# A change to a kernel

A Trainium2 kernel in raw Bass. Each change is traced through the code before it is run; then its result is given, and at the end why.

## The inputs

From the reference program:

~~~python
kernel_name = 'mk_adaln_ffn_d2_seqx_r8_ae1ce8'
~~~

The reference program's inputs, by name, type and shape:

~~~text
x: float32 [64, 32, 512]
cond_128: float32 [64, 128]
fside_S_0: float32 [32]
L0_cond_W0: float32 [128, 128]
L0_cond_b0: float32 [128]
L0_cond_W1: float32 [128, 128]
L0_cond_b1: float32 [128]
L0_cond_W2: float32 [128, 8]
L0_cond_b2: float32 [8]
L0_cond_weight: float32 [8, 32, 32, 1]
L0_cond_bias_k: float32 [8, 32]
L0_ffn_gate_q: int32 [1376, 512]
L0_ffn_gate_scale: float32 [1376]
L0_ffn_gate_A: float32 [512, 32]
L0_ffn_gate_B: float32 [32, 1376]
L0_ffn_up_q: int32 [1376, 512]
L0_ffn_up_scale: float32 [1376]
L0_ffn_up_A: float32 [512, 32]
L0_ffn_up_B: float32 [32, 1376]
L0_ffn_down_q: int32 [512, 1376]
L0_ffn_down_scale: float32 [512]
L0_ffn_down_A: float32 [1376, 32]
L0_ffn_down_B: float32 [32, 512]
L1_cond_weight: float32 [32, 8, 9]
L1_cond_c_weight: float32 [32, 128]
L1_ffn_weight: float32 [512, 512]
~~~

## The kernel

This version passes the check below. Parts that the changes do not touch are left out, as marked.

~~~python
from contextlib import ExitStack
from concourse import mybir
F32 = mybir.dt.float32
F32R = mybir.dt.float32r
BF16 = mybir.dt.bfloat16
I32 = mybir.dt.int32
ACT = mybir.ActivationFunctionType
ALU = mybir.AluOpType
AX_X = mybir.AxisListType.X
P = 128
B, S, H = 64, 32, 512
TOKENS = B * S
I = 1376
R = 32
EXPERTS = 8
TAPS, PAD = 9, 4
CONV_GROUPS = 4
Q_ZERO, Q_STEP, LR_SCALE = 7.5, 0.005, 0.02
FP8_MAX, AMAX_MIN = 448.0, 1e-12
HC = H // P
IC = -(-I // P)
GROUPS = TOKENS // P
GB = P // S
TILE = 512
TILES = TOKENS // TILE
TG = TILE // P
PHASES = H // P
SHIFTS = 3
CG = S // CONV_GROUPS
STEPS = (1,) + (2,) * (GROUPS // 2 - 1) + (1,)
RING = 8
OUTS = 4
WARM = (4, 2, 1, 6, 1, 2)
LRC = R * I // P
MIX_BANK, BIAS_BANK = 5, 4
FIRST_BANK = (6, 3, 7, MIX_BANK)
EARLY = 6
XT = 8
CONV_BANKS = 4
CONV_AFTER = (3, 3, 2, 8)
LATE = GROUPS - TG
LOADS = ((8, 11), (11, 13), (13, 14), (14, 15))
CONV_FROM = tuple(sum(CONV_AFTER[:j]) for j in range(TG))
XMAX, WMAX = GROUPS, GROUPS + 2
W_SPREAD = 5
W_EACH = 3
W_STEPS = 4
ROUND_SCALE, ROUND_MIN = 2.0 ** 20, 1.5 * 2.0 ** 14
COND_WIDTHS = (B, P, P, EXPERTS, 1, 1, EXPERTS)
COND_AT = tuple(sum(COND_WIDTHS[:n]) for n in range(len(COND_WIDTHS)))
COND_COLS = sum(COND_WIDTHS)
OB = P // S
def width(ic):
    return min(P, I - ic * P)
def build(nc, x, cond_pack, cond_w, bias_k, gate_q, up_q, gate_s, up_s,
          lr_a, lr_b, down_q, down_s, down_a, down_b, conv_w, ctx_w, fside, ffn_w,
          batch_mask, ident_in, sel_in, turned, bias_row, lr_b_rows, out):
    with ExitStack() as ctx:
        def sb(name, shape, dt, stack=ctx):
            return stack.enter_context(nc.sbuf_tensor(name, shape, dt))
        def sem(name):
            return ctx.enter_context(nc.semaphore(name))
        ps = ctx.enter_context(nc.psum_tensor("ps", [P, 8, 512], F32))
        x_nat = sb("x_nat", [P, GROUPS, H], F32)
        conv_wt = sb("conv_wt", [P, SHIFTS, P], F32)
        ctx_rhs = sb("ctx_rhs", [P, GB, S], F32R)
        ctx_pick = sb("ctx_pick", [P, GROUPS], F32R)
        mix_kept = sb("mix_kept", [P, H], F32)
        diag = sb("diag", [P, P], F32)
# ... lines 70 to 82 left out
        agg_b = sb("agg_b", [P, TOKENS], F32)
        mix = sb("mix", [P, GROUPS, P], F32)
        a_buf = sb("a_buf", [P, 2, TILE], F32)
        b_buf = sb("b_buf", [P, 2, TILE], F32)
# ... lines 87 to 111 left out
        stage_sel = sb("stage_sel", [P, P], F32, early)
        stage_mask = sb("stage_mask", [P, GB + GROUPS], F32, early)
        stage_side = sb("stage_side", [P, S], F32, early)
        stage_ctx_w = sb("stage_ctx_w", [P, S], F32, early)
        used = 4 * (COND_COLS + 2 * B + 3 * EXPERTS + B + 6 + S + S // OB * P + TILE + HC * 2 * R + P
                    + GB + GROUPS + S + S)
        pad_h = sb("pad_h", [P, (4 * IC * TILE - used) // 4 + 32], F32, early)
        stage_lr_b = sb("stage_lr_b", [P, 2, LRC], F32, early)
# ... lines 120 to 139 left out
        def plain(ap):
            return ap.bitcast(F32)
# ... lines 142 to 200 left out
        x2_ready, x2_last = sem("x2_ready"), sem("x2_last")
        stored, stored_late = sem("stored"), [sem(f"stored_late{j}") for j in range(TG)]
        xt_in = [sem(f"xt_in{n}") for n in range(XT)]
        xt_zero = sem("xt_zero")
        conv_mm, z_ready = sem("conv_mm"), sem("z_ready")
        amax_ready = sem("amax_ready")
        wmax, w_diag, w_row_mm, w_steps = sem("wmax"), sem("w_diag"), sem("w_row_mm"), sem("w_steps")
        xmax, x_diag, x_row_mm, x_steps = sem("xmax"), sem("x_diag"), sem("x_row_mm"), sem("x_steps")
# ... lines 209 to 218 left out
        def slot_width(n):
            kind, ic = slots[n]
            return H if kind == "down" else HC * width(ic)
        def slot(n):
            return x_nat[:, GROUPS - RING + n % RING, 0:slot_width(n)].bitcast(I32)
        def slot_dram(n):
            kind, ic = slots[n]
            a = {"gate": gate_q, "up": up_q, "down": down_q}[kind]
            return a[:, H * ic:H * ic + slot_width(n)]
        def slot_weights(n):
            kind, ic = slots[n]
            w = {"gate": gate_w[:], "up": up_w[:], "down": down_w[:].rearrange("p c n -> p (c n)")}[kind]
            return w[:, H * ic:H * ic + slot_width(n)]
        def bank(ic, n):
            return 4 * (ic % 2) + n
# ... lines 234 to 238 left out
        def by_chunk(ap, k):
            return ap[:, 0:k * H].rearrange("p (c q) -> p c q", c=HC)
        def fused(g):
            return g % 4 != 3
        def evicted_before(g, by_act):
            return sum(fused(e) == by_act for e in range(g))
        def wait_evicted(engine, g):
            if fused(g):
                engine.wait_ge(o_act, evicted_before(g + 1, True))
            else:
                engine.wait_ge(o_dve, evicted_before(g + 1, False))
        def wait_o_free(engine, n, g):
            if n >= OUTS and g == steps[n][0]:
                engine.wait_ge(out_done[n % OUTS], 16 * (n // OUTS))
        def o_rows(n, g):
            j = g - steps[n][0]
            return o_buf[:, n % OUTS, j * H:(j + 1) * H]
        def x_tile(dram, t):
            return dram[t * TILE:(t + 1) * TILE, :].rearrange("(g p) h -> p g h", p=P)
        def mix_cells(src, q, b, g0, g1):
            cells = src[q * S:(q + 1) * S, :].rearrange("p (o g b) -> p b g o", g=GROUPS, b=GB)[:, b, g0:g1]
            blocks = mix[b * S:(b + 1) * S, g0:g1, b * S:(b + 1) * S].rearrange("p g (o q) -> p q g o", q=OB)[:, q]
            return blocks, cells
# ... lines 262 to 264 left out
        def _(sp):
# ... lines 266 to 270 left out
            def load_slot(n):
                if n >= RING:
                    sp.wait_ge(q_ready, n - RING + 1)
                sp.dma_start(slot(n), slot_dram(n)).then_inc(q_in[n % RING], 16)
# ... lines 275 to 309 left out
            def store(g):
                if g == GROUPS - 1:
                    sp.wait_ge(x2_last, 1)
                else:
                    sp.wait_ge(x2_ready, g + 1)
                sp.dma_start(turned[g], x_nat[:, g, :]).then_inc(stored if g < LATE else stored_late[g - LATE], 16)
# ... lines 316 to 335 left out
            for j in range(TG):
                for g in range(*LOADS[j]):
                    load(g)
                store(LATE + j)
            for g in range(LOADS[-1][1], GROUPS):
                load(g)
            for n, (g, k) in enumerate(steps):
# ... lines 343 to 348 left out
                sp.wait_ge(out_done[n], 16 * len(range(n, len(steps), OUTS)))
        @block.tensor
        def _(pe):
            mm = nc.tensor.matmul
            def keep_clock(n):
                for _ in range(n):
                    mm(ps[:, 7, :], warm_ones[:, 0:P], warm_ones[:], start=True, stop=True)
            pe.wait_ge(const_set, 2)
            keep_clock(WARM[0])
            pe.wait_ge(cond_in, 16)
            mm(ps[:, 0, 0:B], w0_sb, cond_sb, start=True, stop=True).then_inc(h0_mm, 1)
            keep_clock(WARM[1])
            pe.wait_ge(h0_act, 1)
            mm(ps[:, 1, 0:B], w1_sb, h0[:], start=True, stop=True).then_inc(h1_mm, 1)
            keep_clock(WARM[2])
            pe.wait_ge(h1_act, 1)
            mm(ps[0:B, 2, 0:EXPERTS], h1[:], w2_sb, start=True, stop=True).then_inc(logit_mm, 1)
            keep_clock(WARM[3])
            pe.wait_ge(soft, 4)
            pe.wait_ge(lr_in, 2 * 16)
            nc.tensor.transpose(ps[0:EXPERTS, 3, 0:B], att[:], ident[0:B, 0:B]).then_inc(att_tr, 1)
            pe.wait_ge(att_ready, 1)
            pe.wait_ge(mixw_in, 2 * 16)
            for o in range(S // OB):
                last = mm(ps[:, MIX_BANK, o * B:(o + 1) * B], cond_w_sb[:, o, :], att_t[:], start=True, stop=True)
            last.then_inc(mix_mm, 1)
            keep_clock(WARM[4])
            pe.wait_ge(att_ready, 2)
            mm(ps[:, BIAS_BANK, :], ones[0:EXPERTS, :], att_bias[:].rearrange("k b s -> k (b s)"),
               start=True, stop=True).then_inc(aggb_mm, 1)
            mm(ps[0:B, 2, 0:S], att_t[:], bias_k_sb[:], start=True, stop=True).then_inc(row_mm, 1)
            def condition(t):
                pe.wait_ge(x_in[t], 16)
                for c in range(HC):
                    to = FIRST_BANK[c] if t == 0 else c
                    if to == MIX_BANK:
                        pe.wait_ge(mix_saved, 1)
                    for g in range(t * TG, (t + 1) * TG):
                        last = mm(ps[:, to, (g % TG) * P:(g % TG + 1) * P], x_nat[:, g, c * P:(c + 1) * P],
                                  mix[:, g, :], start=True, stop=True)
                    last.then_inc(cond_mm, 1)
            def down_repeat(t):
                pe.wait_ge(pd_hi_ready, t + 1)
                pe.wait_ge(pd_lo_ready, t + 1)
                mm(ps[:, 7, :], sel[:], pd[:], start=True, stop=True).then_inc(seld_mm, 1)
            def down_low_rank(t, j):
                if j == 0:
                    pe.wait_ge(t4d_hi_ready, t + 1)
                    pe.wait_ge(t4d_lo_ready, t + 1)
                mm(ps[:, 6 + j % 2, :], t4d[:, j * P:(j + 1) * P], down_b4[:],
                   start=True, stop=True).then_inc(down_l_mm, 1)
            def down(t, j):
                if j == 0:
                    pe.wait_ge(u_ready, t * IC + IC - 1)
                    if t == 0:
                        pe.wait_ge(down_ready, 1)
                if j >= 2:
                    pe.wait_ge(y_ready, t * TG + j - 1)
                for ic in range(IC):
                    k = width(ic)
                    if j == 0:
                        pe.wait_ge(h_lo_ready, t * IC + ic + 1)
                        if t == 0:
                            pe.wait_ge(q_ready, 2 * IC + ic + 1)
                    if j == 1 and ic == 3:
                        down_repeat(t)
                    if j == 1 and ic == 8:
                        down_low_rank(t, 0)
                    for part in (h_hi, h_lo):
                        first, end = ic == 0 and part is h_hi, ic == IC - 1 and part is h_lo
                        if j == 0:
                            low = mm(ps[0:2 * R, 6, :], down_a_w[0:k, ic].rearrange("p m r -> p (m r)"),
                                     part[0:k, ic, :], start=first, stop=end)
                        last = mm(ps[:, 4 + j % 2, :], part[0:k, ic, j * P:(j + 1) * P], down_w[0:k, ic, :],
                                  start=first, stop=end)
                if j == 0:
                    low.then_inc(pd_mm, 1)
                last.then_inc(down_mm, 1)
                if j > 0:
                    down_low_rank(t, j)
            def quantised_chunk(t, ic, m, c):
                if t == 0 and c == 0:
                    pe.wait_ge(q_ready, 2 * ic + m + 1)
                w = (gate_w, up_w)[m]
                k = width(ic)
                for part in (x1_hi, x1_lo):
                    last = mm(ps[0:k, bank(ic, 2 * m), :], w[:, H * ic + c * k:H * ic + (c + 1) * k],
                              part[:, c, :], start=c == 0 and part is x1_hi, stop=c == HC - 1 and part is x1_lo)
                if c == HC - 1:
                    last.then_inc(q_mm, 1)
            def quantised(t, ic, m):
                for c in range(HC):
                    quantised_chunk(t, ic, m, c)
            def low_rank(t, ic, m):
                mm(ps[0:width(ic), bank(ic, 2 * m + 1), :], lr_b4[:, m, ic * P:ic * P + width(ic)], t4[m],
                   start=True, stop=True).then_inc(l_mm, 1)
            def spread(diagonal, to, mm_sem):
                pe.wait_ge(diagonal, 1)
                mm(ps[:, to, 0:P], ones[:], diag[:], start=True, stop=True).then_inc(mm_sem, 1)
            def convolve(g):
                pe.wait_ge(xt_in[g % XT], 16 * (g // XT + 1))
                if g == 0:
                    pe.wait_ge(conv_in, 4 * 16)
                    pe.wait_ge(ctx_ready, 2)
                    pe.wait_ge(u_ready, TILES * IC)
                if g >= CONV_BANKS:
                    pe.wait_ge(z_ready, g - CONV_BANKS + 1)
                    pe.wait_ge(amax_ready, g - CONV_BANKS + 1)
                to = ps[:, g % CONV_BANKS, :]
                for b in range(GB):
                    for k in range(SHIFTS):
                        mm(to[:, b * P:(b + 1) * P], xt[g % XT][:, b, k:k + P], conv_wt[:, k],
                           start=b == 0 and k == 0, stop=False)
                mm(to.rearrange("p (b f o) -> p b f o", b=GB, f=PHASES), ctx_pick[:, g:g + 1].to_broadcast([P, P]),
                   ctx_rhs[:].unsqueeze(2).to_broadcast([P, GB, PHASES, S]),
                   start=False, stop=True).then_inc(conv_mm, 1)
            keep_clock(WARM[5])
            pe.wait_ge(mix_ready, 2)
            condition(0)
            def context():
                pe.wait_ge(conv_in, 4 * 16)
                for m in range(2):
                    last = mm(ps[m * B:(m + 1) * B, 3, 0:S], cond_sb, stage_ctx_w[:], start=True, stop=True)
                last.then_inc(ctx_mm, 1)
            for t in range(TILES):
                if t == 0:
                    pe.wait_ge(lra_ready, 1)
                    pe.wait_ge(aggb_ready, 1)
                    pe.wait_ge(row_ready, 1)
                for c in range(HC):
                    pe.wait_ge(x1_hi_ready, t * HC + c + 1)
                    pe.wait_ge(x1_lo_ready, t * HC + c + 1)
                    for part in (x1_hi, x1_lo):
                        last = mm(ps[:, bank(0, 1), :], lr_a_w[:, c].rearrange("p m v r -> p (m v r)"),
                                  part[:, c, :], start=c == 0 and part is x1_hi,
                                  stop=c == HC - 1 and part is x1_lo)
                    if c == HC - 1:
                        last.then_inc(p_mm, 1)
                    if t == 0:
                        quantised_chunk(0, 0, 0, c)
                        quantised_chunk(0, 0, 1, c)
                        quantised_chunk(0, 1, 0, c)
                if t == 0:
                    quantised(0, 1, 1)
                    context()
                else:
                    quantised(t, 0, 0)
                    quantised(t, 0, 1)
                pe.wait_ge(p_hi_ready, 2 * (t + 1))
                pe.wait_ge(p_lo_ready, 2 * (t + 1))
                if t > 0:
                    pe.wait_ge(y_ready, t * TG)
                for m in range(2):
                    mm(ps[:, bank(1, 2 * m + 1), :], sel[:], pa[m], start=True, stop=True).then_inc(sel_mm, 1)
                if t == 0:
                    pe.wait_ge(ag_ready, 1)
                    quantised(0, 2, 0)
                    pe.wait_ge(lrb_laid, 2 * 16)
                for m in range(2):
                    if t > 0:
                        quantised(t, 1, m)
                    pe.wait_ge(t4_hi_ready, 2 * t + m + 1)
                    pe.wait_ge(t4_lo_ready, 2 * t + m + 1)
                    if t == 0 and m == 1:
                        pe.wait_ge(ctx_sum, 1)
                    low_rank(t, 0, m)
                low_rank(t, 1, 0)
                low_rank(t, 1, 1)
                for ic in range(2, IC):
                    for m in range(2):
                        pe.wait_ge((g_ready, u_ready)[m], t * IC + ic - 1)
                        if t == TILES - 1 and ic == W_SPREAD and m == 0:
                            spread(w_diag, bank(ic, 1), w_row_mm)
                        if t > 0 or ic > 2 or m > 0:
                            quantised(t, ic, m)
                        if t == TILES - 1 and ic == W_SPREAD and m == 0:
                            pe.wait_ge(w_steps, 1)
                        low_rank(t, ic, m)
                for j in range(TG):
                    down(t, j)
                    if t + 1 < TILES and j == TG - 2:
                        if t == 0:
                            pe.wait_ge(mix_rest, OB * GB)
                        condition(t + 1)
                    if t == TILES - 1:
                        for n in range(CONV_AFTER[j]):
                            convolve(CONV_FROM[j] + n)
            spread(x_diag, 6, x_row_mm)
            pe.wait_ge(wq_step, W_STEPS * HC)
            def add_input(g):
                if g >= 8:
                    wait_evicted(pe, g - 8)
                mm(ps[:, g % 8, :], diag[:], x_nat[:, g, :], start=True, stop=False)
            pe.wait_ge(x_scale_ready, 6)
            pe.wait_ge(x2_ready, GROUPS - 1)
            pe.wait_ge(x2_last, 1)
            if fused(0):
                add_input(0)
            for n, (g0, k) in enumerate(steps):
                pe.wait_ge(q_fp8_ready, n + 1)
                for g in range(g0, g0 + k):
                    if not fused(g) and g >= 8:
                        wait_evicted(pe, g - 8)
                    for c in range(HC):
                        last = mm(ps[:, g % 8, :], by_chunk(q_fp8[:, n % 2], k)[:, c, (g - g0) * P:(g - g0 + 1) * P],
                                  ffn_q[:, c * H:(c + 1) * H], start=c == 0 and not fused(g), stop=c == HC - 1)
                    last.then_inc(ffn_mm, 1)
                for g in range(g0 + k, min(g0 + k + 2, GROUPS)):
                    if n + 1 < len(steps) and g < steps[n + 1][0] + steps[n + 1][1] and fused(g):
                        add_input(g)
        @block.scalar
        def _(act):
            copy, activation = ACT.Copy, nc.scalar.activation
            def load_table(n, func):
                activation(stat[:, 3 + n:4 + n], ones[0:B, 0:1], func)
            act.wait_ge(const_set, 1)
            load_table(0, ACT.Gelu)
            act.wait_ge(cond_in, 16)
            act.wait_ge(h0_mm, 1)
            activation(h0[:], ps[:, 0, 0:B], ACT.Gelu, bias=b0_sb).then_inc(h0_act, 1)
            act.wait_ge(h1_mm, 1)
            activation(h1[:], ps[:, 1, 0:B], ACT.Gelu, bias=b1_sb).then_inc(h1_act, 1)
            load_table(1, ACT.Exp)
            act.wait_ge(soft, 2)
            activation(probs[:], logits[:], ACT.Exp, bias=stat[:, 0:1], accum_out=stat[:, 1:2]).then_inc(exp_done, 1)
            load_table(2, ACT.Silu)
            act.wait_ge(lr_in, 2 * 16)
            activation(lr_a_w[:, :, :, 0, :], stage_lr_a[:], copy).then_inc(lra_hi, 1)
            act.wait_ge(lrb_in, 16)
            activation(lr_b_parts[:, :, 0, :], stage_lr_b[:], copy).then_inc(lrb_hi, 1)
            act.wait_ge(mix_mm, 1)
            act.wait_ge(mix_zero, 1)
            for q in range(2, OB):
                for b in range(GB):
                    last = activation(*mix_cells(ps[:, MIX_BANK, :], q, b, 0, TG), copy)
            last.then_inc(mix_ready, 1)
            def split_high(t, c):
                act.wait_ge(xs_ready, t * HC + c + 1)
                activation(x1_hi[:, c, :], split_buf[c], copy).then_inc(x1_hi_ready, 1)
            def split_mixed(t):
                for c in range(HC):
                    split_high(t, c)
            def x_a_high(t):
                act.wait_ge(p_mm, t + 1)
                for m, rows in enumerate(high_rows):
                    activation(pa[m][rows], ps[rows, bank(0, 1), :], copy, scale=LR_SCALE).then_inc(p_hi_ready, 1)
            act.wait_ge(aggb_mm, 1)
            activation(agg_b[:, 0:TILE], ps[:, BIAS_BANK, :], copy).then_inc(aggb_ready, 1)
            act.wait_ge(mix_ready, 2)
            activation(mix_kept[:], ps[:, MIX_BANK, :], copy).then_inc(mix_saved, 1)
            split_mixed(0)
            act.wait_ge(sel_w_in, 16)
            activation(sel[:], stage_sel[:], copy)
            x_a_high(0)
            def spread_rest(q):
                act.wait_ge(mix_saved, 1)
                for b in range(GB):
                    activation(*mix_cells(mix_kept[:], q, b, TG, GROUPS), copy).then_inc(mix_rest, 1)
            def down_weights_high():
                act.wait_ge(down_in, 3 * 16)
                activation(down_a_w[:, :, 0, :], stage_down_a[:], copy).then_inc(down_hi, 1)
                activation(down_b4[:], stage_down_b[:], copy).then_inc(down_hi, 1)
            def repeated_high(t):
                for m in range(2):
                    act.wait_ge(sel_mm, 2 * t + m + 1)
                    activation(t4[m], ps[:, bank(1, 2 * m + 1), :], copy).then_inc(t4_hi_ready, 1)
            def convolution_high():
                act.wait_ge(conv_in, 4 * 16)
                activation(ctx_pick[:], stage_mask[:, GB:], copy).then_inc(ctx_ready, 1)
                act.wait_ge(ctx_full, 1)
                activation(ctx_rhs[:].rearrange("p b o -> p (b o)"), y_buf[:, 1, 0:P], copy).then_inc(ctx_hi, 1)
            def down_parts_high(t):
                act.wait_ge(pd_mm, t + 1)
                activation(pd[0:2 * R, :], ps[0:2 * R, 6, :], copy, scale=LR_SCALE).then_inc(pd_hi_ready, 1)
            def down_high(t):
                act.wait_ge(seld_mm, t + 1)
                activation(t4d[:], ps[:, 7, :], copy).then_inc(t4d_hi_ready, 1)
            def h_high(t, ic):
                n = t * IC + ic
                act.wait_ge(h_ready, n + 1)
                k = width(ic)
                activation(h_hi[0:k, ic, :], a_buf[0:k, ic % 2, :], copy).then_inc(h_hi_ready, 1)
            def conv_evict(g):
                act.wait_ge(conv_mm, g + 1)
                if g == 0:
                    act.wait_ge(q_mm, 2 * TILES * IC)
                activation(t_t[:, :, g * P:(g + 1) * P].rearrange("p f (b o) -> p b f o", b=GB),
                           ps[:, g % CONV_BANKS, :].rearrange("p (b f o) -> p b f o", b=GB, f=PHASES),
                           copy).then_inc(z_ready, 1)
            for t in range(TILES):
                if t > 0:
                    x_a_high(t)
                else:
                    act.wait_ge(scale_ready, 2)
                for ic in range(IC):
                    n = t * IC + ic
                    k = width(ic)
                    act.wait_ge(q_mm, 2 * n + 1)
                    if ic >= 2:
                        act.wait_ge(h_lo_ready, n - 1)
                    activation(a_buf[0:k, ic % 2, :], ps[0:k, bank(ic, 0), :], copy,
                               scale=gate_sc[0:k, ic:ic + 1]).then_inc(ag_ready, 1)
                    act.wait_ge(q_mm, 2 * n + 2)
                    activation(b_buf[0:k, ic % 2, :], ps[0:k, bank(ic, 2), :], copy,
                               scale=up_sc[0:k, ic:ic + 1]).then_inc(au_ready, 1)
                    if ic == 0:
                        repeated_high(t)
                    if t == 0 and ic == 2:
                        down_weights_high()
                    if ic >= 1:
                        h_high(t, ic - 1)
                    if ic == 3 and t == 0:
                        convolution_high()
                    act.wait_ge(g_ready, n + 1)
                    activation(a_buf[0:k, ic % 2, :], a_buf[0:k, ic % 2, :], ACT.Silu).then_inc(silu_ready, 1)
                    if t == 0 and 4 <= ic < 4 + OB:
                        spread_rest(ic - 4)
                    if t == TILES - 1 and W_SPREAD <= ic < W_SPREAD + HC:
                        c = ic - W_SPREAD
                        if c == 0:
                            act.wait_ge(w_steps, 5)
                        else:
                            act.wait_ge(wq_step, (c - 1) * W_STEPS + 1)
                        activation(w_abs16, ffn_f[:, c * H:(c + 1) * H], ACT.Abs,
                                   scale=w_round).then_inc(w_abs, 1)
                h_high(t, IC - 1)
                down_parts_high(t)
                for j in range(TG):
                    if j == 0 and t < TILES - 1:
                        down_high(t)
                    if j == 2 and t < TILES - 1:
                        split_mixed(t + 1)
                    if t == TILES - 1:
                        first, end = CONV_FROM[j], CONV_FROM[j] + CONV_AFTER[j]
                        before = (CONV_AFTER[0], 1, 1, 0)[j]
                        for g in range(first, first + before):
                            conv_evict(g)
                        if j == 0:
                            down_high(t)
                        for g in range(first + before, end):
                            conv_evict(g)
            def magnitude(n, g, k):
                if n >= 2:
                    act.wait_ge(m_ready, n - 1)
                activation(by_chunk(v16[:, n % 2], k), t_t[:, :, g * P:(g + k) * P], ACT.Abs,
                           scale=x_round).then_inc(v_ready, 1)
            def evict(n, g0, k):
                for g in range(g0, g0 + k):
                    wait_o_free(act, n, g)
                    if fused(g):
                        act.wait_ge(ffn_mm, g + 1)
                        activation(o_rows(n, g), ps[:, g % 8, :], copy, scale=out_scale).then_inc(o_act, 1)
            act.wait_ge(x_scale_ready, 1)
            for n, step in enumerate(steps):
                if n == 4:
                    act.wait_ge(x_scale_ready, 4)
                if n >= 4:
                    evict(n - 4, *steps[n - 4])
                magnitude(n, *step)
            for n in range(len(steps) - 4, len(steps)):
                evict(n, *steps[n])
        @block.gpsimd
        def _(pool):
            nc.gpsimd.memset(mix[:], 0.0).then_inc(mix_zero, 1)
            pool.wait_ge(row_ready, 1)
            nc.gpsimd.dma_start(bias_row, row_sb).then_inc(row_stored, 16)
            pool.wait_ge(row_stored, 16)
            nc.gpsimd.dma_start(agg_b[:, TILE:], bias_row.rearrange("b o -> (b o)")[TILE:].partition_broadcast(P)
                                ).then_inc(row_in, 16)
            for t in range(TILES):
                for ic in range(IC):
                    n = t * IC + ic
                    k = width(ic)
                    pool.wait_ge(h_hi_ready, n + 1)
                    nc.gpsimd.tensor_tensor(h_lo[0:k, ic, :], a_buf[0:k, ic % 2, :], plain(h_hi[0:k, ic, :]),
                                            ALU.subtract).then_inc(h_lo_ready, 1)
                for j in range(TG if t + 1 < TILES else TG - 1):
                    n = t * TG + j
                    pool.wait_ge(y_ready, n + 1)
                    nc.gpsimd.tensor_tensor(x_nat[:, n, :], y_buf[:, j % 2, :], x_nat[:, n, :],
                                            ALU.add).then_inc(x2_ready, 1)
        @block.vector
        def _(dve):
            v = nc.vector
            v.memset(ones[:], 1.0).then_inc(const_set, 1)
            v.memset(warm_ones[:], 1.0).then_inc(const_set, 1)
            dve.wait_ge(cond_in, 16)
            dve.wait_ge(logit_mm, 1)
            v.tensor_tensor(logits[:], ps[0:B, 2, 0:EXPERTS], b2_sb, ALU.add).then_inc(soft, 1)
            dve.wait_ge(soft, 1)
            v.tensor_reduce(stat[:, 0:1], logits[:], AX_X, ALU.max, negate=True).then_inc(soft, 1)
            dve.wait_ge(exp_done, 1)
# ... lines 741 to 763 left out
            def convert(n):
                dve.wait_ge(q_in[n % RING], 16 * (n // RING + 1))
                v.tensor_scalar(slot_weights(n), slot(n), Q_ZERO, None, ALU.subtract).then_inc(q_ready, 1)
            def split_mixed(t):
                for c in range(HC):
                    dve.wait_ge(cond_mm, t * HC + c + 1)
                    v.tensor_tensor(split_buf[c], ps[:, FIRST_BANK[c] if t == 0 else c, :], agg_b[:, t * TILE:(t + 1) * TILE],
                                    ALU.add).then_inc(xs_ready, 1)
                    if c == 0 and t == 0:
                        convert(2)
                    if c > 0:
                        split_low(t, c - 1)
                split_low(t, HC - 1)
            def split_low(t, c):
                dve.wait_ge(x1_hi_ready, t * HC + c + 1)
                v.tensor_tensor(x1_lo[:, c, :], split_buf[c], plain(x1_hi[:, c, :]),
                                ALU.subtract).then_inc(x1_lo_ready, 1)
            def x_a_low(t):
                for m in range(2):
                    dve.wait_ge(p_hi_ready, 2 * t + m + 1)
                    v.scalar_tensor_tensor(pa[m][low_rows[m]], ps[high_rows[m], bank(0, 1), :], LR_SCALE,
                                           plain(pa[m][high_rows[m]]), ALU.mult, ALU.subtract).then_inc(p_lo_ready, 1)
            dve.wait_ge(row_mm, 1)
            v.tensor_copy(row_sb, ps[0:B, 2, 0:S]).then_inc(row_ready, 1)
            convert(0)
            convert(1)
            dve.wait_ge(aggb_ready, 1)
            split_mixed(0)
            for n in range(3, EARLY):
                convert(n)
            dve.wait_ge(scale_in, 2 * 16)
            v.tensor_scalar(gate_sc[:], gate_sc[:], Q_STEP, None, ALU.mult).then_inc(scale_ready, 1)
            v.tensor_scalar(up_sc[:], up_sc[:], Q_STEP, None, ALU.mult).then_inc(scale_ready, 1)
            x_a_low(0)
            dve.wait_ge(conv_in, 4 * 16)
            dve.wait_ge(ctx_mm, 1)
            v.tensor_tensor(y_buf[:, 0, 0:S], ps[:, 3, 0:S], stage_side[:], ALU.add).then_inc(ctx_sum, 1)
            dve.wait_ge(ctx_sum, 1)
            v.tensor_tensor(y_buf[:, 1, 0:P].rearrange("p (b o) -> p b o", b=GB),
                            y_buf[:, 0, 0:S].unsqueeze(1).to_broadcast([P, GB, S]),
                            stage_mask[:, 0:GB].unsqueeze(2).to_broadcast([P, GB, S]), ALU.mult).then_inc(ctx_full, 1)
            def down_a_low():
                dve.wait_ge(down_hi, 1)
                v.tensor_tensor(down_a_w[:, :, 1, :], stage_down_a[:], plain(down_a_w[:, :, 0, :]), ALU.subtract)
                dve.wait_ge(down_in, 3 * 16)
                v.tensor_scalar(down_sb[:], down_sb[:], Q_STEP, None, ALU.mult)
            def down_b_low():
                dve.wait_ge(down_hi, 2)
                for q in (1, 3):
                    rows = slice(q * S, (q + 1) * S)
                    last = v.tensor_tensor(down_b4[rows, :], stage_down_b[rows, :], plain(down_b4[rows, :]),
                                           ALU.subtract)
                last.then_inc(down_ready, 1)
            def convolution_low():
                dve.wait_ge(ctx_hi, 1)
                low = ctx_rhs[B:P].rearrange("p b o -> p (b o)")
                v.tensor_tensor(low, y_buf[B:P, 1, 0:P], plain(low), ALU.subtract).then_inc(ctx_ready, 1)
            def down_scaled(t, j):
                n = t * TG + j
                dve.wait_ge(down_mm, n + 1)
                if n >= 2:
                    dve.wait_ge(x2_ready, n - 1)
                v.tensor_tensor(y_buf[:, j % 2, :], ps[:, 4 + j % 2, :], down_sb[:], ALU.mult).then_inc(yq_ready, 1)
            def down_parts_low(t):
                dve.wait_ge(pd_hi_ready, t + 1)
                v.scalar_tensor_tensor(pd[2 * R:P, :], ps[0:2 * R, 6, :], LR_SCALE, plain(pd[0:2 * R, :]), ALU.mult,
                                       ALU.subtract).then_inc(pd_lo_ready, 1)
            def down_low(t):
                dve.wait_ge(t4d_hi_ready, t + 1)
                v.tensor_tensor(t4d[64:P, :], ps[64:P, 7, :], plain(t4d[64:P, :]), ALU.subtract).then_inc(
                    t4d_lo_ready, 1)
            def down_sum(t, j):
                n = t * TG + j
                dve.wait_ge(down_l_mm, n + 1)
                dve.wait_ge(yq_ready, n + 1)
                v.tensor_tensor(y_buf[:, j % 2, :], ps[:, 6 + j % 2, :], y_buf[:, j % 2, :],
                                ALU.add).then_inc(y_ready, 1)
            def diagonal(col, largest, done):
                dve.wait_ge(largest, 1)
                v.tensor_scalar(diag[:], ident[:], amax[:, col:col + 1], None, ALU.mult).then_inc(done, 1)
            def scale_from(row_mm, at, largest, inverse, steps_done):
                dve.wait_ge(row_mm, 1)
                v.tensor_reduce(largest, ps[:, at, 0:P], AX_X, ALU.max).then_inc(steps_done, 1)
                dve.wait_ge(steps_done, 1)
                v.tensor_scalar(largest, largest, AMAX_MIN, None, ALU.max).then_inc(steps_done, 1)
                dve.wait_ge(steps_done, 2)
                v.reciprocal(inverse, largest).then_inc(steps_done, 1)
                dve.wait_ge(steps_done, 3)
            def weight_max(c):
                dve.wait_ge(ffn_in, 16)
                v.tensor_reduce(amax[:, WMAX + c:WMAX + c + 1], ffn_f[:, c * H:(c + 1) * H], AX_X, ALU.max,
                                apply_absolute_value=True).then_inc(wmax_part, 1)
            def weight_largest():
                dve.wait_ge(wmax_part, HC)
                v.tensor_reduce(amax[:, XMAX + 1:XMAX + 2], amax[:, WMAX:WMAX + HC], AX_X, ALU.max).then_inc(wmax, 1)
                diagonal(XMAX + 1, wmax, w_diag)
            def weight_scale():
                scale_from(w_row_mm, bank(W_SPREAD, 1), w_max, w_inv, w_steps)
                v.tensor_scalar(w_scale, w_inv, FP8_MAX, None, ALU.mult).then_inc(w_steps, 1)
                v.tensor_scalar(w_round, w_inv, FP8_MAX, ROUND_SCALE, ALU.mult,
                                ALU.mult).then_inc(w_steps, 1)
                dve.wait_ge(w_steps, 5)
            def round_weight(n):
                c = n // W_STEPS
                w = ffn_f[:, c * H:(c + 1) * H]
                if n > 0:
                    dve.wait_ge(wq_step, n)
                if n % W_STEPS == 0:
                    dve.wait_ge(w_abs, c + 1)
                    v.tensor_scalar(w_m16, w_abs16, ROUND_MIN, None, ALU.max).then_inc(wq_step, 1)
                elif n % W_STEPS == 1:
                    v.scalar_tensor_tensor(w_plus, w, w_scale, w_m16, ALU.mult, ALU.add).then_inc(wq_step, 1)
                elif n % W_STEPS == 2:
                    v.tensor_tensor(w_m16, w_plus, w_m16, ALU.subtract).then_inc(wq_step, 1)
                else:
                    v.tensor_scalar(ffn_q[:, c * H:(c + 1) * H], w_m16, FP8_MAX, -FP8_MAX, ALU.min,
                                    ALU.max).then_inc(wq_step, 1)
            def conv_sum(g):
                dve.wait_ge(conv_mm, g + 1)
                dve.wait_ge(z_ready, g + 1)
                v.tensor_reduce(amax[:, g:g + 1], ps[:, g % CONV_BANKS, :], AX_X, ALU.max,
                                apply_absolute_value=True).then_inc(amax_ready, 1)
            for t in range(TILES):
                if t > 0:
                    x_a_low(t)
                for m in range(2):
                    dve.wait_ge(t4_hi_ready, 2 * t + m + 1)
                    v.tensor_tensor(t4[m][64:P], ps[64:P, bank(1, 2 * m + 1), :], plain(t4[m][64:P]),
                                    ALU.subtract).then_inc(t4_lo_ready, 1)
                for ic in range(IC):
                    n = t * IC + ic
                    k = width(ic)
                    a, b = a_buf[0:k, ic % 2, :], b_buf[0:k, ic % 2, :]
                    if t == 0 and ic == 3:
                        down_a_low()
                    if t == 0 and ic == 4:
                        down_b_low()
                    if t == 0 and ic == 5:
                        convolution_low()
                    if t == 0:
                        for later in range(EARLY + 2 * ic, EARLY + 2 * ic + 2):
                            convert(later)
                    dve.wait_ge(ag_ready, n + 1)
                    dve.wait_ge(l_mm, 2 * n + 1)
                    v.tensor_tensor(a, ps[0:k, bank(ic, 1), :], a, ALU.add).then_inc(g_ready, 1)
                    dve.wait_ge(au_ready, n + 1)
                    dve.wait_ge(l_mm, 2 * n + 2)
                    v.tensor_tensor(b, ps[0:k, bank(ic, 3), :], b, ALU.add).then_inc(u_ready, 1)
                    dve.wait_ge(silu_ready, n + 1)
                    dve.wait_ge(u_ready, n + 1)
                    v.tensor_tensor(a, a, b, ALU.mult).then_inc(h_ready, 1)
                    if t == TILES - 1:
                        if ic in (1, 2):
                            weight_max(2 * ic - 2)
                            weight_max(2 * ic - 1)
                        if ic == 3:
                            weight_largest()
                        if ic == W_SPREAD - 1:
                            weight_scale()
                        if ic >= W_SPREAD:
                            first = W_EACH * (ic - W_SPREAD)
                            for n in range(first, min(first + W_EACH, W_STEPS * HC)):
                                round_weight(n)
                if t == 0:
                    for later in range(EARLY + 2 * IC, 3 * IC):
                        convert(later)
                if t == TILES - 1:
                    dve.wait_ge(q_mm, 2 * TILES * IC)
                    for n in range(XT):
                        for at in (0, P + 1):
                            last = v.memset(xt[n][:, :, at:at + 1], 0.0)
                        last.then_inc(xt_zero, 1)
                down_parts_low(t)
                for j in range(TG):
                    down_scaled(t, j)
                    if j == 0:
                        if t == 0:
                            dve.wait_ge(row_in, 16)
                        if t == TILES - 1:
                            for n in range(CONV_AFTER[0]):
                                conv_sum(n)
                        down_low(t)
                    down_sum(t, j)
                    if j == 2 and t + 1 < TILES:
                        split_mixed(t + 1)
                    if t == TILES - 1 and 0 < j < TG - 1:
                        for n in range(CONV_AFTER[j]):
                            conv_sum(CONV_FROM[j] + n)
            n = GROUPS - 1
            dve.wait_ge(y_ready, n + 1)
            v.tensor_tensor(x_nat[:, n, :], y_buf[:, n % 2, :], x_nat[:, n, :], ALU.add).then_inc(x2_last, 1)
            for g in range(CONV_FROM[-1], GROUPS):
                conv_sum(g)
            dve.wait_ge(amax_ready, GROUPS)
            v.tensor_reduce(amax[:, XMAX:XMAX + 1], amax[:, 0:XMAX], AX_X, ALU.max).then_inc(xmax, 1)
            diagonal(XMAX, xmax, x_diag)
            scale_from(x_row_mm, 6, x_max, x_inv, x_steps)
            v.tensor_scalar(x_round, x_inv, FP8_MAX, ROUND_SCALE, ALU.mult,
                            ALU.mult).then_inc(x_scale_ready, 1)
            v.tensor_scalar(x_scale, x_inv, FP8_MAX, None, ALU.mult).then_inc(x_scale_ready, 1)
            v.tensor_scalar(out_scale, x_max, 1.0 / FP8_MAX, None, ALU.mult).then_inc(x_scale_ready, 1)
            dve.wait_ge(x_scale_ready, 3)
            v.tensor_scalar(out_scale, out_scale, w_max, 1.0 / FP8_MAX, ALU.mult,
                            ALU.mult).then_inc(x_scale_ready, 1)
            dve.wait_ge(x_scale_ready, 4)
            v.reciprocal(out_inv, out_scale).then_inc(x_scale_ready, 1)
            dve.wait_ge(x_scale_ready, 5)
            v.tensor_scalar(diag[:], ident[:], out_inv, None, ALU.mult).then_inc(x_scale_ready, 1)
            def round_from(n, g, k):
                dve.wait_ge(v_ready, n + 1)
                if n >= 2:
                    dve.wait_ge(q_fp8_ready, n - 1)
                v.tensor_scalar(m16[:, n % 2, 0:k * H], v16[:, n % 2, 0:k * H], ROUND_MIN, None,
                                ALU.max).then_inc(m_ready, 1)
            def add_round(n, g, k):
                dve.wait_ge(m_ready, n + 1)
                v.scalar_tensor_tensor(by_chunk(v_plus[:, n % 2], k), t_t[:, :, g * P:(g + k) * P], x_scale,
                                       by_chunk(m16[:, n % 2], k), ALU.mult, ALU.add).then_inc(v_plus_ready, 1)
            def subtract(n, g, k):
                dve.wait_ge(v_plus_ready, n + 1)
                if n >= 2:
                    dve.wait_ge(ffn_mm, steps[n - 1][0])
                v.tensor_tensor(q_fp8[:, n % 2, 0:k * H], v_plus[:, n % 2, 0:k * H], m16[:, n % 2, 0:k * H],
                                ALU.subtract).then_inc(q_fp8_ready, 1)
            def output(n, g0, k):
                for g in range(g0, g0 + k):
                    wait_o_free(dve, n, g)
                    if not fused(g):
                        dve.wait_ge(ffn_mm, g + 1)
                        v.scalar_tensor_tensor(o_rows(n, g), ps[:, g % 8, :], out_scale, x_nat[:, g, :],
                                               ALU.mult, ALU.add).then_inc(o_dve, 1)
# ... lines 995 to 1004 left out
def kernel(x, cond_128, fside_S_0, L0_cond_W0, L0_cond_b0, L0_cond_W1, L0_cond_b1, L0_cond_W2, L0_cond_b2,
# ... lines 1006 to 1013 left out
    def chunked(w):
        w = a(w).T[order].reshape(HC, P, I)
        return np.concatenate([w[:, :, ic * P:ic * P + width(ic)].transpose(1, 0, 2).reshape(P, -1)
                               for ic in range(IC)], axis=1)
    def by_chunk(w):
        w = a(w)
        w = np.concatenate([w, np.zeros((IC * P - I,) + w.shape[1:], w.dtype)])
        return w.reshape(IC, P, -1).transpose(1, 0, 2).reshape(P, -1)
    def broadcast(w, n):
        return np.broadcast_to(a(w)[None, :], (n, len(w)))
# ... lines 1024 to 1038 left out
    row = np.arange(P)[:, None] % B
    batch_mask = np.concatenate([row % GB == np.arange(GB), row // GB == np.arange(GROUPS)],
                                axis=1).astype(np.float32)
    sel = (np.arange(P)[:, None] % R == np.arange(P)[None, :] % R).astype(np.float32)
    arrays = {
# ... lines 1044 to 1050 left out
        "down_a": by_chunk(L0_ffn_down_A), "down_b": np.tile(a(L0_ffn_down_B)[:, order], (4, 1)),
# ... lines 1052 to 1058 left out
    aps = [nc.dram_tensor(k, v.shape, mybir.dt.from_np(v.dtype), kind="ExternalInput").ap()
           for k, v in arrays.items()]
    out = nc.dram_tensor("out", (TOKENS, H), F32, kind="ExternalOutput").ap()
    turned = nc.dram_tensor("turned", (GROUPS, P, H), F32, kind="Internal").ap()
    bias_row = nc.dram_tensor("bias_row", (B, S), F32, kind="Internal").ap()
    lr_b_rows = nc.dram_tensor("lr_b_rows", (2, 2, R, I), F32, kind="Internal").ap()
# ... lines 1065 to 1070 left out
~~~

## The check

Each version is built for the chip and then run in the instruction-level simulator with its race detector on. The run must end, and the outputs must be finite and agree with the reference within bounds. A version can fail by a data race, a semaphore race, a deadlock, NaN or inf, wrong values, a read of memory that it has not written, or a refusal by the build. The simulator fills memory that was never written with NaN and refuses most reads of bytes that still belong to an earlier tile. The race detector takes semaphore waits and drains, with what follows from them, as order. Queue order serves between TensorE's matmuls and transposes, except in the row-tile case below; on another engine it does not order a compute instruction's write after an earlier compute instruction's read, whatever the distance. It also counts as data races, when nothing orders them, two engines on one PSUM bank and 32-partition quadrant, reads included; two matmuls from different row tiles of one tiling mode into one bank and quadrant; and two Pool instructions in which different Q7 cores both read or both write the same 16 partitions, the cores being counted from each operand's start partition. A wait on an engine's compute instruction covers its earlier compute instructions. Most reads of SBUF or PSUM bytes last written under another tensor's name are refused, padding included.

## Change 1, to the kernel above

~~~diff
--- before.py
+++ after.py
@@ -453,7 +453,6 @@
                     pe.wait_ge(u_ready, TILES * IC)
                 if g >= CONV_BANKS:
                     pe.wait_ge(z_ready, g - CONV_BANKS + 1)
-                    pe.wait_ge(amax_ready, g - CONV_BANKS + 1)
                 to = ps[:, g % CONV_BANKS, :]
                 for b in range(GB):
                     for k in range(SHIFTS):
@@ -630,6 +629,7 @@
                 activation(h_hi[0:k, ic, :], a_buf[0:k, ic % 2, :], copy).then_inc(h_hi_ready, 1)
             def conv_evict(g):
                 act.wait_ge(conv_mm, g + 1)
+                act.wait_ge(amax_ready, g + 1)
                 if g == 0:
                     act.wait_ge(q_mm, 2 * TILES * IC)
                 activation(t_t[:, :, g * P:(g + 1) * P].rearrange("p f (b o) -> p b f o", b=GB),
@@ -880,7 +880,6 @@
                                     ALU.max).then_inc(wq_step, 1)
             def conv_sum(g):
                 dve.wait_ge(conv_mm, g + 1)
-                dve.wait_ge(z_ready, g + 1)
                 v.tensor_reduce(amax[:, g:g + 1], ps[:, g % CONV_BANKS, :], AX_X, ALU.max,
                                 apply_absolute_value=True).then_inc(amax_ready, 1)
             for t in range(TILES):
~~~

### Trace

1. The diff, in order.
 - PE `convolve(g)`: drops `pe.wait_ge(amax_ready, g - CONV_BANKS + 1)` and keeps the `z_ready` wait. Banks 0 to 3.
 - ACT `conv_evict(g)`: gains `act.wait_ge(amax_ready, g + 1)` before the copy of bank `g % 4` to `t_t`.
 - DVE `conv_sum(g)`: drops `dve.wait_ge(z_ready, g + 1)`, keeping `conv_mm`. It reads bank `g % 4` and writes `amax[:, g]`.
 The order of the two readers of a bank is reversed: evict then sum becomes sum then evict.

2. Do the two readers still avoid each other in one bank? For g=0, `conv_sum(0)` waits `conv_mm` 1, reads bank 0 and raises `amax_ready` to 1. `conv_evict(0)` waits for that 1, then reads bank 0. For g=4, `conv_sum(4)` needs `conv_mm` 5, which follows `convolve(4)`, which waited `z_ready` 1. Both directions are ordered.

3. Can PE refill a bank too early? `convolve(4)` waits `z_ready` 1; evict 0 was preceded on ACT by `amax_ready` 1, so the DVE read is covered by transitivity. `convolve(15)` waits `z_ready` 12, covering evict 11 and sum 11 in bank 3. Inside the convolution loop this closes.

4. Does the new ACT wait make a cycle? `CONV_AFTER = (3, 3, 2, 8)`, `CONV_FROM = (0, 3, 6, 8)`.
 - j=0: ACT evicts 0..2 need sums 0..2, which DVE issues after `down_scaled(t, 0)` and before `down_low(t)`. They need `conv_mm` 1..3 only, issued by PE right after `down(t, 0)`. ACT then runs `down_high`, whose `seld_mm` comes from `down_repeat` inside `down(t, 1)`; its inputs `pd_hi_ready` and `pd_lo_ready` were raised earlier.
 - j=1: evict 3 needs sum 3, after `down_sum(t, 1)`, whose `down_l_mm` PE raises before `convolve(3)`. `convolve(4)` and `convolve(5)` need `z_ready` 1 and 2, both available.
 - j=2: `convolve(7)` needs `z_ready` 4, thus sum 3, which depends on nothing later on PE.
 - j=3: sums 8..15 follow `down_sum(t, 3)` and `x2_last`; `down_low_rank(t, 3)` is issued before `convolve(8)`, which needs `z_ready` 5. Sums, evictions and convolutions then advance together.
 No cycle appears.

5. Which orders went with the removed DVE wait? Formerly `amax_ready` 16 implied `z_ready` 16, so everything DVE did after `dve.wait_ge(amax_ready, GROUPS)` also stood behind every eviction. Now it stands only behind the matmuls, with the evictions that PE had waited for before them, and DVE's own reads. Who used that order?

6. After the last convolution PE issues `spread(x_diag, 6, x_row_mm)` into bank 6, not a convolution bank. It then waits `wq_step`, `x_scale_ready` 6, `x2_ready` 15 and `x2_last` 1. `fused(0)` holds since 0 % 4 is 0, so `add_input(0)` writes `ps[:, 0, :]` with `start=True`; for g=0 it has no `wait_evicted`.

7. Bank 0 is last evicted by `conv_evict(12)`, raising `z_ready` to 13. Is that copy before `add_input(0)`? The highest `z_ready` wait on PE is 12, in `convolve(15)`. `x_scale_ready` 1..6 are DVE instructions after `amax_ready` 16, `xmax`, `x_diag` and `x_row_mm`; none waits on an ACT convolution eviction. `wq_step` takes `w_abs` from ACT, issued earlier in its queue. `x2_ready` comes from Pool after `y_ready`; `x2_last` is DVE. No path from evict 12 reaches PE.

8. Does `q_fp8_ready` rescue it? Its chain passes `v_ready`, raised by ACT `magnitude(0)` after evict 15, so the FFN matmuls into banks 0 to 3 are covered. But `pe.wait_ge(q_fp8_ready, n + 1)` stands in the loop after `add_input(0)`. The partly omitted `load` affects `xt`; the omitted DVE lines 995-1004 come after the sixth `x_scale_ready` increment.

9. Evict 12 reads all 128 partitions of bank 0 and `add_input(0)` writes the same cells. The Trainium skill's PSUM page states that a TensorE write with a ScalarE read in one bank and quadrant collides unless software orders them. In time the copy probably finishes long before, so values may come out right, but the detector judges order by semaphores.

10. Steps 2 to 4 find no deadlock and no fault inside the loop. Step 7 leaves one certain unordered pair on every schedule: ACT's read of bank 0 in `conv_evict(12)` and PE's write in `add_input(0)`. The forecast is a data race there.

Verdict before the run: it fails with a data race (chance of passing: 5 in 100).

### Result

The version failed with a data race.

~~~text
PsumBankConflict: PSUM bank conflict (core 0): PE WRITE(ps) and the earlier Activation READ(ps) both use PSUM bank 0, partitions 0-31, and nothing orders them: the earlier instruction is Activation instruction #272 and engine PE is only synchronized with Activation instructions through #271.
Prior Instruction I-2819 : ACT Activation wait:S[amax_ready]>=13 out=[dt.float32@t_t_set+1536:[[8192, 128], [32, 4], [2048, 4], [1, 32]]] in=[dt.float32@ps_set:[[4096, 128], [1, 512]], 0, 1, 0] func=ActivationFunctionType.Copy  update:S[z_ready]++1
Current Instruction I-2154 :  PE Matmult wait:S[x2_last]>=1 out=[dt.float32@ps_set:[[4096, 128], [1, 512]]] in=[dt.float32@x_nat_set:[[8192, 128], [1, 512]], dt.float32@diag_set:[[128, 128], [1, 128]]] start_tensor_calc=True stop_tensor_calc=False tile_size=(128, 128) tile_position=(0, 0) 
~~~

## Trying a fix

Step 7 found this fault. The earlier Activation READ of bank 0, waiting amax_ready>=13, is conv_evict(12); the PE WRITE waiting x2_last>=1 is add_input(0). PE needs z_ready 13, GROUPS - CONV_BANKS + 1, ahead of that write.

~~~diff
--- before.py
+++ after.py
@@ -542,4 +542,5 @@
             pe.wait_ge(x2_ready, GROUPS - 1)
             pe.wait_ge(x2_last, 1)
+            pe.wait_ge(z_ready, GROUPS - CONV_BANKS + 1)
             if fused(0):
                 add_input(0)
~~~

The wait puts add_input(0) behind eviction 12, and sum 12 precedes that eviction. Evictions 13 to 15 precede v_ready 1, hence q_fp8_ready 1, which PE awaits before touching banks 1 to 3. No eviction or sum needs a later PE instruction, so no cycle arises, and later z_ready increments come from one queue. The remaining risk is an order lost at a left-out line, which looks small. Chance of passing: 93 in 100.

The patched version passed the check.

The run confirms that the wait for `z_ready` 13 closes the reported pair and that the swapped order of sum and eviction finishes without a deadlock; the patched version was not run on a chip. The patch cures the fault by real order and adds no more than needed: evictions 13 to 15 stay free until `q_fp8_ready`. Against the version that failed it rules out only the overlap of `add_input(0)` with eviction 12, since the wait for `z_ready` 12 in `convolve(15)` already covered evictions up to 11; the kernel before the change ruled it out too. The printed lines show no other place to mend.

## Why change 1 failed

The rule is that a PSUM bank may be refilled only behind every reader of its old contents, whichever engine reads. Before the change, `dve.wait_ge(z_ready, g + 1)` in `conv_sum` put `amax_ready` 16 behind `z_ready` 16, so `x_scale_ready` 6 carried every eviction to PE.

The Trainium skill's PSUM page states that a TensorE write and a ScalarE read in one bank and quadrant at once raise `PSUM_COLLISION`, so a chip would be exposed if they overlapped.

The trace in hindsight. The forecast of a data race was right, and the pair is the one that the message names. Step 7 decided it, and step 8's check that `q_fp8_ready` is awaited only after `add_input(0)` holds in the printed loop. Step 8 mentions the left-out `load` and DVE lines, but the verdict does not rest on them. The absence of deadlock argued in step 4 is supported by the patched version, which passed with the same swapped order.

To carry over. When two readers of a PSUM bank swap order, check every later writer of that bank, also outside the loop, for an order that came only through the reader that used to be last.
